# A change to a kernel

A Trainium2 kernel in raw Bass. Each change is traced through the code before it is run; then its result is given, and at the end why.

## The kernel

This version passes the check below. Parts that the changes do not touch are left out, as marked.

~~~python
import concourse.bass as bass
from concourse import mybir
from contextlib import ExitStack
import math
def lm_tower_kernel(
    nc: bass.Bass,
    tok_ids: bass.AP,
    var_ids: bass.AP,
    tok_table: bass.AP,
    fam_onehot: bass.AP,
    var_cols: bass.AP,
    var_int: bass.AP,
# ... lines 13 to 37 left out
):
# ... lines 39 to 42 left out
    P = 128
    BATCH, S = var_ids.shape
    JB = S // P
    NV, NF = fam_onehot.shape
    NG = 32
    IN, H = W1.shape
    D = W2.shape[1]
# ... lines 50 to 55 stand in the diff
    VW = NF + 4
    SEL = NF + NG
    CW = 2 + 2 * NF + 2 * NG
    GROUPS = N // 2
    TG = 3
    TILES = GROUPS * TG
    WR, AR, ER = 4, 6, 6
    BY_ACT = (2,5)
    ACC = JB * (1 + N - 2 * len(BY_ACT))
    LO, HI = 0.0001, 10.0
    MID, HALF = (HI + LO) / 2.0, (HI - LO) / 2.0
# ... lines 67 to 71 left out
    with ctx:
        def sb(name, shape, dt=f32):
            return ctx.enter_context(nc.sbuf_tensor(name, shape, dt))
        def sem(name):
            return ctx.enter_context(nc.semaphore(name))
        ident = sb("ident", [P, P])
        ident_bf = sb("ident_bf", [P, P], bf16)
        bidiag = sb("bidiag", [P, P + 1])
        before = sb("before", [P, P])
        ones = sb("ones", [P, P])
        shift = sb("shift", [P, P])
        edge = sb("edge", [P, P])
        avg = sb("avg", [P, P])
        avg_edge = sb("avg_edge", [P, P])
# ... lines 86 to 89 left out
        tok_sb = sb("tok_sb", [P, BATCH * JB], i32)
# ... lines 91 to 97 left out
        w1g = sb("w1g", [IN, H])
        b1_sb = sb("b1_sb", [H, 1])
        bias1 = sb("bias1", [H, 1])
        w2_sb = sb("w2_sb", [H + 1, D])
        scale_sb = sb("scale_sb", [H + 1, 1])
        abias_lo = sb("abias_lo", [P, N])
# ... lines 104 to 114 stand in the diff
        wq1_lo = sb("wq1_lo", [P, FF], bf16)
        wq1_hi = sb("wq1_hi", [DH, FF], bf16)
        w2raw = sb("w2raw", [P, FC, D])
        aw2_row = sb("aw2_row", [P, D])
        raw2_row = sb("raw2_row", [P, D])
        wq2 = sb("wq2", [P, FC, D], bf16)
# ... lines 121 to 126 left out
        aw1_col = sb("aw1_col", [P, FC])
        up_scale = sb("up_scale", [P, FC])
        up_bias = sb("up_bias", [P, FC])
        down_scale = sb("down_scale", [P, D])
        down_bias = sb("down_bias", [P, D])
        idx = sb("idx", [P, JB], i32)
        vid_b = sb("vid_b", [NV, S], i32)
        onehot = sb("onehot", [NV, S])
        feat = sb("feat", [P, JB, IN])
# ... lines 136 to 147 left out
        xhatT = sb("xhatT", [IN, S])
        hidT = sb("hidT", [H + 1, S])
        h0 = sb("h0", [P, JB, D])
        stat2 = sb("stat2", [P, JB, 6])
        mv2 = sb("mv2", [P, JB, 2])
        rstd2 = sb("rstd2", [P, JB])
# ... lines 154 to 160 stand in the diff
        soft = sb("soft", [P, JB, D])
        delta = sb("delta", [P, JB, D])
        junk = sb("junk", [P, JB, D])
        sumsq = sb("sumsq", [P, JB])
        rrms = sb("rrms", [P, JB])
        lnd = sb("lnd", [P, JB, 2 * P])
        root = sb("root", [P, JB, D])
# ... lines 168 to 170 left out
        lndT_lo = sb("lndT_lo", [P, S])
        lndT_hi = sb("lndT_hi", [P, S])
# ... lines 173 to 187 left out
        xqT = sb("xqT", [P, 2, S], bf16)
        up = sb("up", [P, FC, S])
        hq = sb("hq", [P, FC, S], bf16)
        h1b = sb("h1b", [P, JB, D])
        y = sb("y", [P, JB, D])
        v_ps = ctx.enter_context(nc.psum_tensor("v_ps", [P, 2, 512], f32))
# ... lines 194 to 199 stand in the diff
        k_ffn_step = sem("k_ffn_step")
        k_pool = sem("k_pool")
# ... lines 202 to 206 left out
        a_ready = sem("a_ready")
# ... lines 208 to 214 left out
        idx_done = sem("idx_done")
        gathered = sem("gathered")
# ... lines 217 to 219 left out
        mask_done = sem("mask_done")
# ... lines 221 to 225 left out
        xhat_done = sem("xhat_done")
# ... lines 227 to 231 left out
        h0_done = sem("h0_done")
        stat2_done = sem("stat2_done")
        rstd2_done = sem("rstd2_done")
        xn_done = sem("xn_done")
        xT_mm = sem("xT_mm")
# ... lines 237 to 242 stand in the diff
        sumsq_done = sem("sumsq_done")
        clamp_done = sem("clamp_done")
        bcur_done = sem("bcur_done")
        rrms_done = sem("rrms_done")
        delta_done = sem("delta_done")
        lnd_done = sem("lnd_done")
        root_done = sem("root_done")
        lndT_mm = sem("lndT_mm")
        lndT_done = sem("lndT_done")
        xin_mm = sem("xin_mm")
        xin_done = sem("xin_done")
        s_done = sem("s_done")
        skip_done = sem("skip_done")
        c_done = sem("c_done")
# ... lines 257 to 262 left out
        up_done = sem("up_done")
# ... lines 264 to 270 left out
        def after(eng, semaphore, value):
            if not isinstance(value, int) or value > 0:
                eng.wait_ge(semaphore, value)
        def let_pass(eng):
            eng.sem_inc(passed, 1)
        def passes(eng, body):
            body(-2, head=True, front=False, main=False, back=False)
            body(-1, head=True, front=True, main=False, back=False)
            body(0, head=True, front=True, main=True, back=False)
            body(1, head=True, front=True, main=True, back=True)
            with eng.Fori(2, BATCH - 2) as b:
                body(b, head=True, front=True, main=True, back=True)
            body(BATCH - 2, head=False, front=True, main=True, back=True)
            body(BATCH - 1, head=False, front=False, main=True, back=True)
# ... lines 285 to 294 stand in the diff
        @block.sync
# ... lines 296 to 302 stand in the diff
            const(gamma_sb[:, :], ln_gamma)
# ... lines 304 to 326 stand in the diff
                if head:
                    after(sp, onehot_done, b + 2)
                    sp.dma_start(vid_b[:, :], var_ids[bass.ds(b + 2, 1), :].broadcast_to([NV, S])).then_inc(vid_in, 16)
                if isinstance(b, int) and b == -2:
# ... lines 331 to 339 left out
            def store(row):
                sp.wait_ge(y_done, row + 1)
# ... lines 342 to 345 left out
            sp.wait_ge(stored, 16 * BATCH)
        @block.gpsimd
        def _(pool):
            made = [0]
            def const(ins):
                made[0] += 1
                ins.then_inc(k_pool, 1)
            def select_where(tile, width, base, fill, op=ALU.not_equal, step=-1, mult=1):
# ... lines 354 to 361 stand in the diff
            select_where(bidiag[:, :], P + 1, 0, 1.0)
            select_where(bidiag[:, :], P + 1, 1, 1.0)
            select_where(before[:, :], P, 0, 1.0, op=ALU.is_ge)
            select_where(shift[:, :], P, 1, 1.0)
            select_where(edge[:, :], P, -(P - 1), 1.0)
            select_where(avg[:, :], P, 0, 0.25)
# ... lines 368 to 371 left out
            const(pool.iota(col_id[:, :], pattern=[[1, NG]], base=0, channel_multiplier=0,
                            allow_small_or_imprecise_dtypes=True))
            assert made[0] == POOL_CONSTS
            pool.iota(feat[:, :, VW + NT], pattern=[[P, JB]], base=0, channel_multiplier=1,
                      allow_small_or_imprecise_dtypes=True).then_inc(k_pool, 1)
            pool.memset(minus_half[:, :], -0.5).then_inc(k_pool, 1)
# ... lines 378 to 384 stand in the diff
                let_pass(pool)
                pool.tensor_scalar(dst, var, scale, eps, ALU.mult, ALU.add).then_inc(done, 1)
                pool.wait_ge(done, value - 1)
                pool.tensor_tensor(dst, dst, minus_half[:, :], ALU.pow).then_inc(done, 1)
# ... lines 389 to 395 stand in the diff
                    pool.wait_ge(bcur_done, b + 1)
                    pool.wait_ge(s_done, b + 1)
                after(pool, v_ready, TILES * b + TG * (g - WR + 1))
# ... lines 399 to 407 left out
            def add_products(b, g):
# ... lines 409 to 412 left out
                for nn in range(2):
                    after(pool, prod_added, 2 * before_it + nn)
                    pool.tensor_tensor(acc[:, :, :], acc[:, :, :], prod[:, nn, :, :], ALU.add).then_inc(prod_added, 1)
            def body(b, head, front, main, back):
# ... lines 417 to 432 stand in the diff
                        power(rstd3[:, :], mv3[:, :, 1], LN_EPS, 1.0, rstd3_done, 3 * b - 1)
                        pool.wait_ge(rstd3_done, 3 * b - 1)
                        let_pass(pool)
                        pool.tensor_scalar(rstd3[:, :], rstd3[:, :], inv_a1[:, 0:1], None, ALU.mult).then_inc(rstd3_done, 1)
                    if back and k == 5:
                        after(pool, y_done, b - 1)
                        pool.tensor_tensor(h1b[:, :, :], h1[:, :, :],
                                           down_bias[:, :].unsqueeze(1).broadcast_to([P, JB, D]), ALU.add).then_inc(h1b_done, 1)
# ... lines 441 to 446 left out
                    if front and k == 12:
                        after(pool, acc_step, ACC * b + JB)
                        pool.wait_ge(xn_done, b + 2)
                        pool.tensor_tensor(skip0[:, :, :], xn[:, :, :],
                                           d_row[:, :].unsqueeze(1).broadcast_to([P, JB, D]), ALU.mult).then_inc(skip_done, 1)
# ... lines 452 to 461 left out
                    if back and k == 23:
                        pool.wait_ge(scaled, b)
                        after(pool, stored, 16 * (b - 1))
                        after(pool, h1b_done, b)
                        pool.tensor_tensor(y[:, :, :], xq_raw[:, :, :], h1b[:, :, :], ALU.add).then_inc(y_done, 1)
# ... lines 467 to 472 stand in the diff
            def make_abar(b, k):
                g, r = divmod(k, TG)
                tile = TILES * b + k
                after(act, scan_done, tile - AR + 1)
                if k == 0:
                    act.wait_ge(lndT_done, b + 1)
                src, bias = (lndT_lo, abias_lo[:, 2 * g + r:2 * g + r + 1]) if r < 2 else (lndT_hi, abias_hi[:, g:g + 1])
                nc.scalar.activation(abar[:, k % AR, :], src[:, :], ACT.Tanh, bias=bias, scale=-0.5).then_inc(a_ready, 1)
            def products(b, g):
                before_it = len(BY_ACT) * b + BY_ACT.index(g)
                act.wait_ge(c_done, 4 * b + 3)
                after(act, prod_added, 2 * before_it)
                for half in range(2):
                    act.wait_ge(eT_ready, 2 * (GROUPS * b + g) + half + 1)
                    for j in (2 * half, 2 * half + 1):
                        for nn in range(2):
# ... lines 489 to 495 stand in the diff
                        make_abar(b, ahead)
                    if front and ahead >= TILES:
                        make_abar(b + 1, ahead - TILES)
                    if main and k % TG == 1 and k // TG - 1 in BY_ACT:
                        products(b, k // TG - 1)
                    if front and k == 0:
                        act.wait_ge(xT_mm, b + 2)
                        nc.scalar.copy(xT_lo[:, :], side[:, 0, :])
# ... lines 504 to 521 stand in the diff
                        nc.scalar.activation(flat, flat, ACT.Ln, bias=1.0).then_inc(soft_log, 1)
                        nc.scalar.preload_act_table_set("gelu_and_others")
                    if head and k == 5:
                        act.wait_ge(var_mm, b + 3)
                        after(act, xhat_done, b + 2)
                        ps = side[:, 0, 0:JB * (VW + SEL)].rearrange("p (j f) -> p j f", j=JB)
                        nc.scalar.copy(feat[:, :, NT:NT + VW], ps[:, :, 0:VW])
                        nc.scalar.copy(select[:, :, :], ps[:, :, VW:VW + SEL]).then_inc(var_done, 1)
                    if front and k == 7:
                        act.wait_ge(soft_done, b + 2)
                        for j in range(JB):
                            last = nc.scalar.activation(junk[:, j, :], soft[:, j, :], ACT.Square, accum_out=sumsq[:, j:j + 1])
                        last.then_inc(sumsq_done, 1)
                    if back and k == 6:
                        act.wait_ge(xqT_mm, b)
                        nc.scalar.copy(xqT[:, 0, :], side_bf[:, 1, 0:S])
                        nc.scalar.copy(xqT[0:DH, 1, :], side_bf[0:DH, 1, S:2 * S]).then_inc(xqT_done, 1)
                    if back and k in UP_SLOT:
                        c, bank = UP_SLOT[k]
                        act.wait_ge(up_mm, FC * (b - 1) + c + 1)
                        if c == 0:
                            after(act, hq_done, 4 * (b - 1))
                        nc.scalar.activation(up[:, c, :], side[:, bank, :], ACT.Gelu, bias=up_bias[:, c:c + 1],
                                             scale=up_scale[:, c:c + 1]).then_inc(up_done, 1)
                    if back and k in (13, 17):
                        half = 0 if k == 13 else 1
# ... lines 548 to 571 stand in the diff
                    if head and k == 15:
                        act.wait_ge(hid_mm, b + 3)
                        nc.scalar.activation(hidT[0:H, :], side[0:H, 0, :], ACT.Gelu, bias=bias1[:, 0:1]).then_inc(hid_done, 1)
                    if head and k == 17:
                        act.wait_ge(h0_mm, b + 3)
# ... lines 577 to 587 stand in the diff
            dve.wait_ge(k_pool, POOL_ALL)
            dve.wait_ge(k_load, 16 * CONST_LOADS)
            nc.vector.tensor_copy(vintf[:, :], vint[:, :]).then_inc(k_step, 1)
# ... lines 591 to 602 left out
            nc.vector.tensor_tensor(bias1[:, :], side[0:H, 0, 0:1], b1_sb[:, :], ALU.add).then_inc(k_made, 1)
            dve.wait_ge(k_made, 1)
            def scan(b, k):
                tile = TILES * b + k
                dve.wait_ge(v_ready, tile + 1)
                dve.wait_ge(a_ready, tile + 1)
# ... lines 609 to 630 left out
            def statistics(src, stat, mv, done, value):
                for j in range(JB):
                    last = nc.vector.bn_stats(stat[:, j, :], src[:, j, :])
                last.then_inc(done, 1)
                dve.wait_ge(done, value - 1)
                let_pass(dve)
                for j in range(JB):
                    last = nc.vector.bn_aggr(mv[:, j, :], stat[:, j, :])
                last.then_inc(done, 1)
            def prepare_ffn(part):
                def link(ins):
                    prepared[0] += 1
                    ins.then_inc(k_ffn_step, 1)
                    dve.wait_ge(k_ffn_step, prepared[0])
                if part == 0:
                    dve.wait_ge(k_ffn_load, 16 * FFN_LOADS)
                    link(nc.vector.reciprocal(raw2_row[:, :], aw2_row[:, :]))
                    link(nc.vector.reduce_sum(a1[:, :], aa1_row[:, :], axis=AXX))
                    link(nc.vector.reduce_sum(a2[:, :], aa2_row[:, :], axis=AXX))
                    link(nc.vector.tensor_scalar(a1[:, :], a1[:, :], 1.0 / D, None, ALU.mult))
                    link(nc.vector.tensor_scalar(a2[:, :], a2[:, :], 1.0 / FF, None, ALU.mult))
                    link(nc.vector.reciprocal(inv_a1[:, :], a1[:, :]))
                    link(nc.vector.reciprocal(inv_a2[:, :], a2[:, :]))
                    link(nc.vector.tensor_scalar(cap[:, :], inv_a2[:, :], 10.0, QP, ALU.mult, ALU.min))
                    link(nc.vector.tensor_scalar(up_scale[:, :], aw1_col[:, :], a1[:, 0:1], None, ALU.mult))
                    link(nc.vector.tensor_scalar(down_scale[:, :], aw2_row[:, :], a2[:, 0:1], None, ALU.mult))
                if part == 1:
                    link(nc.vector.reciprocal(aw1_row[:, :], aw1_row[:, :]))
                if part in (2, 3, 4):
                    raw, inv, quant = (
                        (wraw_lo[:, :], aw1_row[:, :], wq1_lo[:, :]),
                        (wraw_hi[:, :], aw1_row[0:DH, :], wq1_hi[:, :]),
                        (w2raw[:, :, :], raw2_row[:, :].unsqueeze(1).broadcast_to([P, FC, D]), wq2[:, :, :]))[part - 2]
                    link(nc.vector.tensor_tensor(raw, raw, inv, ALU.mult))
                    link(nc.vector.tensor_scalar(raw, raw, QP, QN, ALU.min, ALU.max))
                    nc.vector.tensor_scalar(quant, raw, MAGIC, MAGIC, ALU.add, ALU.subtract).then_inc(k_ffn, 1)
            prepared = [0]
            def body(b, head, front, main, back):
                for k in range(TILES):
                    if main:
                        scan(b, k)
                        if k >= TG and k % TG == 2:
# ... lines 673 to 682 stand in the diff
                    if head and k == 0:
                        dve.wait_ge(vid_in, 16 * (b + 3))
                        nc.vector.tensor_scalar(onehot[:, :], vid_b[:, :], row_id[:, 0:1], None, ALU.is_equal).then_inc(onehot_done, 1)
# ... lines 686 to 688 left out
                    if main and k == 3:
                        after(dve, acc_step, ACC * b)
                        dve.wait_ge(c_done, 4 * b + 2)
                        nc.vector.tensor_copy(c_cur[:, :, :], c_next[:, :, :]).then_inc(c_done, 1)
                        nc.vector.reduce_sum(kappa[:, :], cb[:, :, :], axis=AXX).then_inc(c_done, 1)
                        dve.wait_ge(c_done, 4 * b + 4)
# ... lines 695 to 698 left out
                    if front and k == 6:
                        dve.wait_ge(soft_log, 3 * (b + 2))
                        nc.vector.scalar_tensor_tensor(soft[:, :, :], z[:, :, :], 0.0, soft[:, :, :], ALU.max,
                                                       ALU.add).then_inc(soft_done, 1)
                    if back and k == 5:
                        dve.wait_ge(rstd3_done, 3 * b)
                        after(dve, y_done, b - 1)
                        for j in range(JB):
                            last = nc.vector.tensor_scalar(xq_raw[:, j, :], h1[:, j, :], mv3[:, j, 0:1], rstd3[:, j:j + 1],
                                                           ALU.subtract, ALU.mult)
                        last.then_inc(xq_done, 1)
# ... lines 710 to 713 left out
                    if head and k == 7:
                        dve.wait_ge(idx_done, b + 3)
                        nc.vector.tensor_scalar(special[:, :], idx[:, :], 3.0, None, ALU.is_ge).then_inc(mask_done, 1)
                        dve.wait_ge(mask_done, 3 * (b + 2) + 1)
                        dve.wait_ge(gathered, 16 * JB * (b + 3))
                        after(dve, cum_mm, b + 2)
                        nc.vector.scalar_tensor_tensor(run[:, :, 0], feat[:, :, 0], 0.0, special[:, :],
                                                       ALU.is_gt, ALU.mult).then_inc(mask_done, 1)
                        dve.wait_ge(mask_done, 3 * (b + 2) + 2)
                        nc.vector.tensor_tensor(run[:, :, 1], feat[:, :, 1], run[:, :, 0], ALU.mult).then_inc(mask_done, 1)
# ... lines 724 to 793 left out
                    if head and k == 22:
                        dve.wait_ge(rstd2_done, 2 * (b + 3))
                        for j in range(JB):
                            last = nc.vector.tensor_scalar(xn[:, j, :], h0[:, j, :], mv2[:, j, 0:1], rstd2[:, j:j + 1],
                                                           ALU.subtract, ALU.mult)
                        last.then_inc(xn_done, 1)
            passes(dve, body)
        @block.tensor
        def _(pe):
            pe.wait_ge(k_pool, POOL_ALL)
            pe.wait_ge(k_load, 16 * CONST_LOADS)
            nc.tensor.matmul(side[0:H, 0, 0:1], w1_sb[:, :], beta_sb[:, :], start=True, stop=True).then_inc(k_bias, 1)
            pe.wait_ge(k_made, 1)
            def weigh(b, k):
# ... lines 808 to 812 left out
                for j in range(JB):
                    cols = P + 1 if j < JB - 1 else P
                    last = nc.tensor.matmul(v_ps[:, k % 2, j * P:j * P + cols], w[:, g % WR, j, r, :], bidiag[:, 0:cols],
                                            start=(j == 0), stop=(j == JB - 1), skip_group_check=True)
                last.then_inc(v_ready, 1)
            def turn(b, g):
                for half in range(2):
                    if g - 1 in BY_ACT:
                        pe.wait_ge(prod_ready, 2 * (len(BY_ACT) * b + BY_ACT.index(g - 1)) + half + 1)
                    else:
                        after(pe, acc_step, ACC * b + (steps_before(g) if g else 0) - JB * (1 - half))
                    if half == 0:
                        pe.wait_ge(scan_done, TILES * b + TG * (g + 1))
                    for r in range(TG):
                        for j in (2 * half, 2 * half + 1):
                            dst = (e_ps[:, j, r * D:r * D + P] if r < 2
                                   else e_ps[:, j, 0:2 * D].rearrange("p (a d) -> p a d", a=2)[:, :, P:D])
                            last = nc.tensor.transpose(dst, e[:, (TG * g + r) % ER, j * P:(j + 1) * P], ident[:, :])
                    last.then_inc(eT_ready, 1)
            def up_matmul(b, c, bank):
# ... lines 833 to 839 stand in the diff
                    if back and k == 0:
                        turn(b - 1, GROUPS - 1)
                    if k not in (1, 4, 7, 10, 13, 16, 19, 22) and main and k + 2 < TILES:
                        weigh(b, k + 2)
                    if k not in (1, 4, 7, 10, 13, 16, 19, 22) and front and k + 2 >= TILES:
                        weigh(b + 1, k + 2 - TILES)
                    if front and k == 0:
                        pe.wait_ge(xn_done, b + 2)
                        after(pe, lndT_done, b + 1)
                        after(pe, scaled, b - 1)
                        for j in range(JB):
                            nc.tensor.transpose(side[:, 0, j * P:(j + 1) * P], xn[:, j, 0:P], ident[:, :])
                        for j in range(JB):
                            last = nc.tensor.transpose(side[0:DH, 1, j * P:(j + 1) * P], xn[:, j, P:D], ident[:, :])
# ... lines 854 to 870 stand in the diff
                        pe.wait_ge(onehot_done, b + 3)
                        if front:
                            pe.wait_ge(soft_log, 3 * (b + 1) + 1)
                        for j in range(JB):
                            last = nc.tensor.matmul(side[:, 0, j * (VW + SEL):(j + 1) * (VW + SEL)],
                                                    onehot[:, j * P:(j + 1) * P], var_table[:, :], start=True, stop=True)
                        last.then_inc(var_mm, 1)
                    if back and k == 6:
                        pe.wait_ge(xq_done, 3 * b)
                        pe.wait_ge(k_ffn, 3)
                        if front:
                            pe.wait_ge(soft_log, 3 * (b + 1) + 1)
                        else:
                            pe.wait_ge(lndT_done, BATCH)
# ... lines 885 to 887 left out
                        for j in range(JB):
                            last = nc.tensor.transpose(side_bf[0:DH, 1, S + j * P:S + (j + 1) * P], xq[:, j, P:D], ident_bf[:, :])
                        last.then_inc(xqT_mm, 1)
# ... lines 891 to 906 left out
                    if front and k == 10:
                        if head:
                            pe.wait_ge(cum_done, 3 * (b + 3))
                        if back:
                            pe.wait_ge(up_done, FC * (b - 1) + 2)
                        for a in range(2):
                            nc.tensor.matmul(side[:, a, 0:2 * D], avg[:, :], xn[:, 2 * a:2 * a + 2, :], start=True, stop=False,
                                             skip_group_check=True)
                        nc.tensor.matmul(side[:, 0, D:2 * D], avg_edge[:, :], xn[:, 0, :], start=False, stop=True,
# ... lines 916 to 921 stand in the diff
                        pe.wait_ge(up_done, FC * (b - 1) + 2)
                        up_matmul(b, *UP_SLOT[k])
                    if head and k == 14:
                        pe.wait_ge(xhat_done, b + 3)
# ... lines 926 to 932 stand in the diff
                        last.then_inc(xhatT_mm, 1)
                    if head and k == 15:
                        pe.wait_ge(xhatT_done, b + 3)
                        let_pass(pe)
                        nc.tensor.matmul(side[0:H, 0, :], w1g[:, :], xhatT[:, :], start=True, stop=True).then_inc(hid_mm, 1)
                    if back and k in (14, 16):
                        pe.wait_ge(up_done, FC * (b - 1) + (4 if k == 14 else 5))
                        up_matmul(b, *UP_SLOT[k])
                    if head and k == 17:
                        pe.wait_ge(hid_done, b + 3)
                        if back:
                            pe.wait_ge(up_done, FC * b)
                        for j in range(JB):
# ... lines 946 to 962 stand in the diff
                            pe.wait_ge(lndT_done, b + 2)
                        for j in range(JB):
                            for c in range(FC):
                                last = nc.tensor.matmul(side[:, j // 2, (j % 2) * D:(j % 2 + 1) * D], hq[:, c, j * P:(j + 1) * P],
                                                        wq2[:, c, :], start=(c == 0), stop=(c == FC - 1))
                        last.then_inc(down_mm, 1)
# ... lines 969 to 974 left out
def kernel(**inputs):
# ... lines 976 to 987 left out
    arrays = dict(
        tok_ids=lanes(_np.asarray(inputs["x"])), var_ids=_np.asarray(inputs["itok_BS_0_511"]),
        tok_table=_np.stack([t["token_" + n] for n in ("has_int", "log_norm", "signed_norm", "is_zero", "is_one", "is_pow2")], 1),
# ... lines 991 to 994 left out
        tok_scale=t["scale"].reshape(1, 1),
        A_log_lo=A_log[:128], A_log_hi=_np.concatenate([A_log[128:, 0::2], A_log[128:, 1::2]], 0),
        D_param=row(a["D_param"]), W_bc=a["W_bc"], W_dt=a["W_dt"], W_dtp=a["W_dtp"], b_dt=row(a["b_dt"]),
        rms_scale=row(a["rms_scale"]),
# ... lines 999 to 1010 left out
~~~

## The check

Each version is built for the chip and then run in the instruction-level simulator with its race detector on. The run must end, and the outputs must be finite and agree with the reference within bounds. A version can fail by a data race, a semaphore race, a deadlock, NaN or inf, wrong values, a read of memory that it has not written, or a refusal by the build. The simulator fills memory that was never written with NaN and refuses most reads of bytes that still belong to an earlier tile.

## Change 1, to the kernel above

~~~diff
--- before.py
+++ after.py
@@ -50,6 +50,7 @@
     DH = D - P
     N = A_log_lo.shape[1]
     R = W_dt.shape[1]
+    XR = -(-(2 * N + R) // 32) * 32
     FF = ffn_w1T.shape[1]
     FC = FF // P
     NT = 6
@@ -104,11 +105,9 @@
         abias_hi = sb("abias_hi", [P, N // 2])
         d_row = sb("d_row", [P, D])
         rms_row = sb("rms_row", [P, D])
-        wbc_lo = sb("wbc_lo", [P, 2 * N])
-        wbc_hi = sb("wbc_hi", [DH, 2 * N])
-        wdt_lo = sb("wdt_lo", [P, R])
-        wdt_hi = sb("wdt_hi", [DH, R])
-        wdtp = sb("wdtp", [H + 1, D])
+        wx_lo = sb("wx_lo", [P, XR])
+        wx_hi = sb("wx_hi", [DH, XR])
+        wdtp = sb("wdtp", [XR + 1, D])
         wraw_lo = sb("wraw_lo", [P, FF])
         wraw_hi = sb("wraw_hi", [DH, FF])
         aw1_row = sb("aw1_row", [P, FF])
@@ -154,7 +153,7 @@
         xn = sb("xn", [P, JB, D])
         xT_lo = sb("xT_lo", [P, S])
         xT_hi = sb("xT_hi", [DH, S])
-        dtT = sb("dtT", [H + 1, S])
+        bcdtT = sb("bcdtT", [XR + 1, S])
         bc = sb("bc", [P, JB, 2 * N])
         b_cur = sb("b_cur", [P, JB, N])
         z = sb("z", [P, JB, D])
@@ -194,6 +193,7 @@
         e_ps = ctx.enter_context(nc.psum_tensor("e_ps", [P, JB, 512], f32))
         side = ctx.enter_context(nc.psum_tensor("side", [P, 2, 512], f32))
         side_bf = side[:, :, :].bitcast(bf16)
+        k_tok = sem("k_tok")
         k_load = sem("k_load")
         k_step = sem("k_step")
         passed = sem("passed")
@@ -237,6 +237,7 @@
         xT_done = sem("xT_done")
         dtbc_mm = sem("dtbc_mm")
         dtbc_done = sem("dtbc_done")
+        bc_done = sem("bc_done")
         pre_mm = sem("pre_mm")
         soft_log = sem("soft_log")
         soft_done = sem("soft_done")
@@ -285,10 +286,11 @@
             body(BATCH, head=False, front=False, main=False, back=True)
         def steps_before(g):
             return JB * (1 + 2 * (g - sum(o < g for o in BY_ACT)))
-        CONST_LOADS = 24
+        CONST_LOADS = 23
         FFN_LOADS = 7
-        PREPARE = [2, 8, 14, 15, 21]
-        POOL_CONSTS = 23
+        PREPARE = {(-2, 8): 0, (-2, 16): 1, (-1, 2): 2, (-1, 3): 3, (-1, 4): 4}
+        POOL_ZEROS = 3
+        POOL_CONSTS = 24
         POOL_ALL = POOL_CONSTS + 4
         UP_SLOT = {8: (0, 1), 9: (1, 1), 12: (2, 0), 13: (3, 1), 14: (4, 1), 16: (5, 1)}
         block = ctx.enter_context(nc.Block())
@@ -296,7 +298,7 @@
         def _(sp):
             def const(dst, src):
                 sp.dma_start(dst, src).then_inc(k_load, 16)
-            const(tok_sb[:, :], tok_ids)
+            sp.dma_start(tok_sb[:, :], tok_ids).then_inc(k_tok, 16)
             const(var_table[:, 0:NF], fam_onehot)
             const(var_table[:, NF:VW], var_cols)
             const(vint[:, :], var_int)
@@ -304,23 +306,11 @@
             const(beta_sb[:, :], ln_beta)
             const(w1_sb[:, :], W1)
             const(b1_sb[:, :], b1)
-            const(w2_sb[0:H, :], W2)
-            const(w2_sb[H:H + 1, :], b2)
-            const(scale_sb[:, :], tok_scale[0:1, :].broadcast_to([H + 1, 1]))
-            const(abias_lo[:, :], A_log_lo)
-            const(abias_hi[:, :], A_log_hi)
-            const(d_row[:, :], D_param[0:1, :].broadcast_to([P, D]))
-            const(rms_row[:, :], rms_scale[0:1, :].broadcast_to([P, D]))
-            const(wbc_lo[:, :], W_bc[0:P, :])
-            const(wbc_hi[:, :], W_bc[P:D, :])
-            const(wdt_lo[:, :], W_dt[0:P, :])
-            const(wdt_hi[:, :], W_dt[P:D, :])
-            sp.wait_ge(k_pool, POOL_CONSTS)
-            const(wdtp[0:R, :], W_dtp)
-            const(wdtp[H:H + 1, :], b_dt)
-            const(aw1_col[:, :], alpha_w1_col)
-            const(up_bias[:, :], ffn_b1)
-            const(down_bias[:, :], ffn_b2[0:1, :].broadcast_to([P, D]))
+            sp.wait_ge(k_pool, POOL_ZEROS)
+            const(wx_lo[:, 0:2 * N], W_bc[0:P, :])
+            const(wx_hi[:, 0:2 * N], W_bc[P:D, :])
+            const(wdtp[2 * N:2 * N + R, :], W_dtp)
+            const(wdtp[XR:XR + 1, :], b_dt)
             def ffn_const(dst, src):
                 sp.dma_start(dst, src).then_inc(k_ffn_load, 16)
             def body(b, head, front, main, back):
@@ -354,8 +344,23 @@
                 pool.wait_ge(k_pool, made[0])
                 const(pool.affine_select(out=tile, in_=tile, compare_op=op, fill=fill, base=base,
                                          pattern=[[step, width]], channel_multiplier=mult))
+            def gather(b):
+                after(pool, mask_done, 3 * (b + 2))
+                pool.tensor_copy(idx[:, :], tok_sb[:, bass.ds((b + 2) * JB, JB)]).then_inc(idx_done, 1)
+                after(pool, xhat_done, b + 2)
+                pool.wait_ge(idx_done, b + 3)
+                let_pass(pool)
+                for j in range(JB):
+                    pool.indirect_dma_start(
+                        out=feat[:, j, 0:NT], out_offset=None, in_=tok_table,
+                        in_offset=bass.IndirectOffsetOnAxis(ap=idx[:, j:j + 1], axis=0)).then_inc(gathered, 16)
+            for tile in (wx_lo, wx_hi, wdtp):
+                const(pool.memset(tile[:, :], 0.0))
+            assert made[0] == POOL_ZEROS
+            pool.wait_ge(k_tok, 16)
+            gather(-2)
             for tile, value in ((ident, 0.0), (ident_bf, 0.0), (bidiag, 0.0), (before, 0.0), (ones, 1.0),
-                                (shift, 0.0), (edge, 0.0), (avg, 0.0), (avg_edge, 0.0), (wdtp, 0.0), (dtT, 0.0)):
+                                (shift, 0.0), (edge, 0.0), (avg, 0.0), (avg_edge, 0.0)):
                 const(pool.memset(tile[:, :], value))
             select_where(ident[:, :], P, 0, 1.0)
             select_where(ident_bf[:, :], P, 0, 1.0)
@@ -378,7 +383,7 @@
             pool.wait_ge(k_pool, POOL_CONSTS + 2)
             pool.memset(hidT[H:H + 1, :], 1.0).then_inc(k_pool, 1)
             pool.wait_ge(k_pool, POOL_CONSTS + 3)
-            pool.memset(dtT[H:H + 1, :], 1.0).then_inc(k_pool, 1)
+            pool.memset(bcdtT[XR:XR + 1, :], 1.0).then_inc(k_pool, 1)
             pool.wait_ge(k_pool, POOL_ALL)
             pool.wait_ge(k_load, 16 * CONST_LOADS)
             def power(dst, var, eps, scale, done, value):
@@ -389,7 +394,7 @@
             def build_w(b, g):
                 slot = g % WR
                 if g == 0:
-                    pool.wait_ge(dtbc_done, b + 1)
+                    pool.wait_ge(bc_done, b + 1)
                     after(pool, w_ready, GROUPS * b)
                     let_pass(pool)
                     pool.tensor_copy(b_cur[:, :, :], bc[:, :, 0:N]).then_inc(bcur_done, 1)
@@ -417,16 +422,8 @@
                 for k in range(TILES):
                     if main and k % TG == 2 and k < TILES - 2 * TG:
                         build_w(b, k // TG + 2)
-                    if head and k == 0:
-                        after(pool, mask_done, 3 * (b + 2))
-                        pool.tensor_copy(idx[:, :], tok_sb[:, bass.ds((b + 2) * JB, JB)]).then_inc(idx_done, 1)
-                        after(pool, xhat_done, b + 2)
-                        pool.wait_ge(idx_done, b + 3)
-                        let_pass(pool)
-                        for j in range(JB):
-                            pool.indirect_dma_start(
-                                out=feat[:, j, 0:NT], out_offset=None, in_=tok_table,
-                                in_offset=bass.IndirectOffsetOnAxis(ap=idx[:, j:j + 1], axis=0)).then_inc(gathered, 16)
+                    if head and k == 0 and not (isinstance(b, int) and b == -2):
+                        gather(b)
                     if back and k == 4:
                         pool.wait_ge(k_ffn, 3)
                         pool.wait_ge(stat3_done, 2 * b)
@@ -467,6 +464,21 @@
             passes(pool, body)
         @block.scalar
         def _(act):
+            def const(dst, src):
+                act.dma_start(dst, src).then_inc(k_load, 16)
+            const(w2_sb[0:H, :], W2)
+            const(w2_sb[H:H + 1, :], b2)
+            const(scale_sb[:, :], tok_scale[0:1, :].broadcast_to([H + 1, 1]))
+            const(abias_lo[:, :], A_log_lo)
+            const(abias_hi[:, :], A_log_hi)
+            const(d_row[:, :], D_param[0:1, :].broadcast_to([P, D]))
+            const(rms_row[:, :], rms_scale[0:1, :].broadcast_to([P, D]))
+            const(aw1_col[:, :], alpha_w1_col)
+            const(up_bias[:, :], ffn_b1)
+            const(down_bias[:, :], ffn_b2[0:1, :].broadcast_to([P, D]))
+            act.wait_ge(k_pool, POOL_ZEROS)
+            const(wx_lo[:, 2 * N:2 * N + R], W_dt[0:P, :])
+            const(wx_hi[:, 2 * N:2 * N + R], W_dt[P:D, :])
             act.wait_ge(k_pool, POOL_ALL)
             act.wait_ge(k_load, 16 * CONST_LOADS)
             act.wait_ge(k_made, 1)
@@ -489,7 +501,27 @@
                             n = 2 * g + nn
                             last = nc.scalar.mul(prod[:, nn, j, :], e_ps[:, j, nn * D:(nn + 1) * D], c_cur[:, j, n:n + 1])
                     last.then_inc(prod_ready, 1)
+            def clamp(b):
+                act.wait_ge(delta_done, b + 2)
+                nc.scalar.activation(delta[:, :, :], delta[:, :, :], ACT.Tanh, bias=-MID / HALF,
+                                     scale=1.0 / HALF).then_inc(clamp_done, 1)
+                nc.scalar.preload_act_table_set("natural_log_exp_and_others")
+                act.wait_ge(clamp_done, b + 2)
+                after(act, lndT_mm, b + 1)
+                nc.scalar.activation(lnd[:, :, 0:D], delta[:, :, :], ACT.Ln, bias=MID, scale=HALF)
+                nc.scalar.activation(lnd[:, :, D:2 * P], delta[:, :, P:D], ACT.Ln, bias=MID,
+                                     scale=HALF).then_inc(lnd_done, 1)
+                act.wait_ge(lnd_done, b + 2)
+                after(act, s_done, b + 1)
+                nc.scalar.activation(root[:, :, :], lnd[:, :, 0:D], ACT.Exp, scale=0.5).then_inc(root_done, 1)
+                nc.scalar.preload_act_table_set("gelu_and_others")
+            def copy_lndT(b):
+                act.wait_ge(lndT_mm, b + 2)
+                after(act, a_ready, TILES * (b + 1))
+                nc.scalar.copy(lndT_lo[:, :], side[:, 0, :])
+                nc.scalar.copy(lndT_hi[:, :], side[:, 1, :]).then_inc(lndT_done, 1)
             def body(b, head, front, main, back):
+                first_front = isinstance(b, int) and b == -1
                 for k in range(TILES):
                     ahead = k + 4
                     if main and ahead < TILES:
@@ -504,18 +536,19 @@
                         nc.scalar.copy(xT_hi[:, :], side[0:DH, 1, :]).then_inc(xT_done, 1)
                     if front and k == 2:
                         act.wait_ge(dtbc_mm, b + 2)
-                        nc.scalar.copy(dtT[0:R, :], side[0:R, 0, :])
-                        after(act, bcur_done, b + 1)
-                        after(act, c_done, 4 * b + 2)
-                        nc.scalar.copy(bc[:, :, :], side[:, 1, 0:JB * 2 * N].rearrange("p (j n) -> p j n", j=JB)).then_inc(dtbc_done, 1)
+                        nc.scalar.copy(bcdtT[0:XR, :], side[0:XR, 0, :]).then_inc(dtbc_done, 1)
                     if front and k == 3:
                         act.wait_ge(pre_mm, b + 2)
                         flat = soft[:, :, :].rearrange("p (a j) d -> p a (j d)", a=2)
+                        after(act, bcur_done, b + 1)
+                        after(act, c_done, 4 * b + 2)
+                        nc.scalar.copy(bc[:, :, :], side[:, 0, 2 * D:2 * D + JB * 2 * N].rearrange(
+                            "p (j n) -> p j n", j=JB)).then_inc(bc_done, 1)
                         after(act, delta_done, b + 1)
+                        nc.scalar.copy(z[:, :, :].rearrange("p (a j) d -> p a (j d)", a=2), side[:, :, 0:2 * D])
+                        nc.scalar.activation(flat, side[:, :, 0:2 * D], ACT.Abs).then_inc(soft_log, 1)
                         let_pass(act)
                         nc.scalar.preload_act_table_set("natural_log_exp_and_others")
-                        nc.scalar.copy(z[:, :, :].rearrange("p (a j) d -> p a (j d)", a=2), side[:, :, 0:2 * D])
-                        nc.scalar.activation(flat, side[:, :, 0:2 * D], ACT.Abs).then_inc(soft_log, 1)
                         act.wait_ge(soft_log, 3 * (b + 1) + 1)
                         nc.scalar.activation(flat, flat, ACT.Exp, scale=-1.0).then_inc(soft_log, 1)
                         act.wait_ge(soft_log, 3 * (b + 1) + 2)
@@ -548,24 +581,17 @@
                         part = up[:, half * (FC // 2):(half + 1) * (FC // 2), :]
                         act.wait_ge(up_done, FC * (b - 1) + (half + 1) * (FC // 2))
                         nc.scalar.mul(part, part, inv_a2[:, 0:1]).then_inc(hq_scaled, 1)
-                    if front and k == 11:
-                        act.wait_ge(delta_done, b + 2)
-                        nc.scalar.activation(delta[:, :, :], delta[:, :, :], ACT.Tanh, bias=-MID / HALF,
-                                             scale=1.0 / HALF).then_inc(clamp_done, 1)
-                        nc.scalar.preload_act_table_set("natural_log_exp_and_others")
-                        act.wait_ge(clamp_done, b + 2)
-                        after(act, lndT_mm, b + 1)
-                        nc.scalar.activation(lnd[:, :, 0:D], delta[:, :, :], ACT.Ln, bias=MID, scale=HALF)
-                        nc.scalar.activation(lnd[:, :, D:2 * P], delta[:, :, P:D], ACT.Ln, bias=MID,
-                                             scale=HALF).then_inc(lnd_done, 1)
-                        act.wait_ge(lnd_done, b + 2)
-                        after(act, s_done, b + 1)
-                        nc.scalar.activation(root[:, :, :], lnd[:, :, 0:D], ACT.Exp, scale=0.5).then_inc(root_done, 1)
-                        nc.scalar.preload_act_table_set("gelu_and_others")
+                    if front and k == 10 and first_front:
+                        clamp(b)
                     if front and k == 10:
                         act.wait_ge(xin_mm, b + 2)
                         nc.scalar.copy(xin[:, :, :].rearrange("p (a j) d -> p a (j d)", a=2),
                                        side[:, :, 0:2 * D]).then_inc(xin_done, 1)
+                    if front and k == 11:
+                        if first_front:
+                            copy_lndT(b)
+                        else:
+                            clamp(b)
                     if head and k == 14:
                         act.wait_ge(xhatT_mm, b + 3)
                         nc.scalar.copy(xhatT[:, :], side[0:IN, 0, :]).then_inc(xhatT_done, 1)
@@ -577,11 +603,8 @@
                         after(act, skip_done, 2 * (b + 2))
                         nc.scalar.copy(h0[:, :, :].rearrange("p (a j) d -> p a (j d)", a=2),
                                        side[:, :, 0:2 * D]).then_inc(h0_done, 1)
-                    if front and k == 19:
-                        act.wait_ge(lndT_mm, b + 2)
-                        after(act, a_ready, TILES * (b + 1))
-                        nc.scalar.copy(lndT_lo[:, :], side[:, 0, :])
-                        nc.scalar.copy(lndT_hi[:, :], side[:, 1, :]).then_inc(lndT_done, 1)
+                    if front and k == 19 and not first_front:
+                        copy_lndT(b)
             passes(act, body)
         @block.vector
         def _(dve):
@@ -673,10 +696,10 @@
                             accumulate(b, k // TG - 1)
                     if back and k == 2:
                         accumulate(b - 1, GROUPS - 1)
-                    if isinstance(b, int) and b == -1 and k in PREPARE:
-                        prepare_ffn(PREPARE.index(k))
+                    if isinstance(b, int) and (b, k) in PREPARE:
+                        prepare_ffn(PREPARE[b, k])
                     if main and k == 0:
-                        dve.wait_ge(dtbc_done, b + 1)
+                        dve.wait_ge(bc_done, b + 1)
                         after(dve, c_done, 4 * b)
                         nc.vector.tensor_copy(c_next[:, :, :], bc[:, :, N:2 * N]).then_inc(c_done, 1)
                         nc.vector.tensor_tensor(cb[:, :, :], bc[:, :, 0:N], bc[:, :, N:2 * N], ALU.mult).then_inc(c_done, 1)
@@ -833,7 +856,21 @@
                 nc.tensor.matmul(side[:, bank, :], wq1_lo[:, c * P:(c + 1) * P], xqT[:, 0, :], start=True, stop=False)
                 nc.tensor.matmul(side[:, bank, :], wq1_hi[:, c * P:(c + 1) * P], xqT[0:DH, 1, :], start=False,
                                  stop=True).then_inc(up_mm, 1)
+            def turn_lnd(b, head):
+                pe.wait_ge(lnd_done, b + 2)
+                if isinstance(b, int) and b == -1:
+                    pe.wait_ge(xin_done, b + 2)
+                elif head:
+                    pe.wait_ge(h0_done, b + 3)
+                else:
+                    pe.wait_ge(up_done, FC * b)
+                for j in range(JB):
+                    nc.tensor.transpose(side[:, 0, j * P:(j + 1) * P], lnd[:, j, 0:P], ident[:, :])
+                for j in range(JB):
+                    last = nc.tensor.transpose(side[:, 1, j * P:(j + 1) * P], lnd[:, j, P:2 * P], ident[:, :])
+                last.then_inc(lndT_mm, 1)
             def body(b, head, front, main, back):
+                first_front = isinstance(b, int) and b == -1
                 for k in range(TILES):
                     if main and k and k % TG == 0:
                         turn(b, k // TG - 1)
@@ -854,17 +891,17 @@
                         last.then_inc(xT_mm, 1)
                     if front and k == 2:
                         pe.wait_ge(xT_done, b + 2)
-                        nc.tensor.matmul(side[0:R, 0, :], wdt_lo[:, :], xT_lo[:, :], start=True, stop=False)
-                        nc.tensor.matmul(side[0:R, 0, :], wdt_hi[:, :], xT_hi[:, :], start=False, stop=True)
-                        for j in range(JB):
-                            dst = side[:, 1, j * 2 * N:(j + 1) * 2 * N]
-                            nc.tensor.matmul(dst, xT_lo[:, j * P:(j + 1) * P], wbc_lo[:, :], start=True, stop=False)
-                            last = nc.tensor.matmul(dst, xT_hi[:, j * P:(j + 1) * P], wbc_hi[:, :], start=False, stop=True)
+                        nc.tensor.matmul(side[0:XR, 0, :], wx_lo[:, :], xT_lo[:, :], start=True, stop=False)
+                        last = nc.tensor.matmul(side[0:XR, 0, :], wx_hi[:, :], xT_hi[:, :], start=False, stop=True)
                         last.then_inc(dtbc_mm, 1)
                     if front and k == 3:
                         pe.wait_ge(dtbc_done, b + 2)
-                        for j in range(JB):
-                            last = nc.tensor.matmul(side[:, j // 2, (j % 2) * D:(j % 2 + 1) * D], dtT[:, j * P:(j + 1) * P],
+                        let_pass(pe)
+                        for j in range(JB):
+                            nc.tensor.transpose(side[:, 0, 2 * D + j * 2 * N:2 * D + (j + 1) * 2 * N],
+                                                bcdtT[0:2 * N, j * P:(j + 1) * P], ident[0:2 * N, 0:2 * N])
+                        for j in range(JB):
+                            last = nc.tensor.matmul(side[:, j // 2, (j % 2) * D:(j % 2 + 1) * D], bcdtT[:, j * P:(j + 1) * P],
                                                     wdtp[:, :], start=True, stop=True)
                         last.then_inc(pre_mm, 1)
                     if head and k == 5:
@@ -916,6 +953,8 @@
                                          skip_group_check=True)
                         nc.tensor.matmul(side[:, 1, 0:2 * D], avg_edge[:, :], xn[:, 1:3, :], start=False, stop=True,
                                          skip_group_check=True).then_inc(xin_mm, 1)
+                    if front and k == 11 and first_front:
+                        turn_lnd(b, head)
                     if back and k in (12, 13):
                         if front:
                             pe.wait_ge(xin_done, b + 2)
@@ -926,7 +965,7 @@
                         if back:
                             pe.wait_ge(up_done, FC * (b - 1) + 3)
                         elif front:
-                            pe.wait_ge(xin_done, b + 2)
+                            pe.wait_ge(lndT_done if first_front else xin_done, b + 2)
                         let_pass(pe)
                         for j in range(JB):
                             last = nc.tensor.transpose(side[0:IN, 0, j * P:(j + 1) * P], xhat[:, j, :], ident[:, :])
@@ -946,17 +985,8 @@
                             last = nc.tensor.matmul(side[:, j // 2, (j % 2) * D:(j % 2 + 1) * D], hidT[:, j * P:(j + 1) * P],
                                                     w2_sb[:, :], start=True, stop=True)
                         last.then_inc(h0_mm, 1)
-                    if front and k == 19:
-                        pe.wait_ge(lnd_done, b + 2)
-                        if head:
-                            pe.wait_ge(h0_done, b + 3)
-                        else:
-                            pe.wait_ge(up_done, FC * b)
-                        for j in range(JB):
-                            nc.tensor.transpose(side[:, 0, j * P:(j + 1) * P], lnd[:, j, 0:P], ident[:, :])
-                        for j in range(JB):
-                            last = nc.tensor.transpose(side[:, 1, j * P:(j + 1) * P], lnd[:, j, P:2 * P], ident[:, :])
-                        last.then_inc(lndT_mm, 1)
+                    if front and k == 19 and not first_front:
+                        turn_lnd(b, head)
                     if back and k == 21:
                         pe.wait_ge(hq_done, 4 * b)
                         if front:
~~~

### Trace

**Step 1. Hunks in order.**
- `XR` is added, `2N+R` rounded up to 32.
- `wbc_*`/`wdt_*` become `wx_lo`/`wx_hi`; `wdtp` gets `XR+1` rows.
- `dtT` becomes `bcdtT [XR+1, S]`.
- Semaphores `k_tok` and `bc_done` are added.
- `CONST_LOADS` is 23, `POOL_CONSTS` 24, `POOL_ZEROS` 3, and `PREPARE` is a dict.
- SP: the token load uses `k_tok`, and part of the constants move to ACT.
- Pool: `gather` is a function, three zero memsets come first, `gather(-2)` is early, the ones row sits in `bcdtT`, and `build_w` waits on `bc_done`.
- ACT: it issues constant DMAs; `clamp` and `copy_lndT` are functions; `bc` is copied at k=3 from side bank 0; pass -1 runs the clamp at k=10 and the lnd copy at k=11.
- DVE: FFN preparation is earlier, and `bc_done` is waited on.
- PE: one merged projection, transposes of B/C at k=3, `turn_lnd` at k=11 in pass -1, and a changed wait at k=14.

**Step 2. Sizes.** `lnd` holds `D:2 * P` filled from `P:D`, so D=192 and DH=64. Slots reach 23 and `side[0:H, 0, :]` takes S=512, so JB=4, N=16, TILES=24. R is not printed. XR is `2N+R` rounded up to 32, and `wdtp` has `XR+1` rows. The slice `2 * D : 2 * D + JB * 2 * N` is 384 to 512, which ends exactly at the 2 KiB bank.

**Step 3. Do the counts match?** Loads on SP: var_table twice, vint, gamma, beta, w1, b1 = 7, then wx twice, wdtp, b_dt = 11. ACT: w2, b2, scale, abias twice, d_row, rms_row, aw1_col, up_bias, down_bias = 10, then wx twice = 12. The total is 23. All printed waits on `k_load` ask for the full 16·23, so two queues sharing it cannot satisfy a partial wait. Pool constants: the old 23 was 11 memsets plus 12 others; the new count is 3+9+12 = 24. Both asserts hold.

**Step 4. Zeroing against DMA.** The memsets of wx_lo, wx_hi and wdtp are Pool's increments 1 to 3 of `k_pool`. SP and ACT each do `wait_ge(k_pool, POOL_ZEROS)` before writing those tiles. SP writes wx columns 0:32 and ACT columns 32:32+R, which are disjoint. The Pool memsets wait for nothing, so no cycle forms. wdtp rows 32:32+R and row XR arrive after the zeros; rows 0:32 stay zero, so B and C do not leak into dt. The padding columns of wx are zero, so bcdtT rows above 2N+R are finite zeros, not NaN. PE waits for both full counts before use.

**Step 5. Early gather.** `pool.wait_ge(k_tok, 16)` covers tok_sb. For b=-2 the mask and xhat waits are zero and skipped; the copy makes idx_done 1, and `wait_ge(idx_done, b + 3)` asks 1. Four indirect DMAs write `feat[:, j, 0:NT]`. The later `pool.iota(feat[:, :, VW + NT], ...)` writes another column. DVE at k=7 waits `idx_done` 1 and `gathered` 64. Body(-2) skips the gather; body(-1) asks mask_done 3 as before. Each occurs once.

**Step 6. Merged projection.** PE k=2 writes side[0:XR, 0] after `xT_done`, whose increment sits on the second ACT copy, so both banks have been read. K is 128 then 64, with start then stop. ACT copies XR rows, giving `dtbc_done`. Row XR was set to ones by Pool within `POOL_ALL`.

**Step 7. PE k=3.** It waits `dtbc_done`, so bank 0 is free; bank 1 was last read by the xT_hi copy behind `xT_done`. A transpose of [32,128] with a 32×32 identity gives [128,32], fp32 into columns 384+32j. Could the following `start=True` matmuls in bank 0 destroy these values? The Trainium skill's PSUM page says the first-matmul flag clears the bits over the bank and not the data, and the dt matmuls write columns 0:384 only. Nothing accumulates afterwards. The data stays readable. Token and feature order match `bc[:, j, n]`.

**Step 8. bc and its users.** ACT k=3 waits `pre_mm`, then `bcur_done >= b+1` and `c_done >= 4b+2`: Pool's and DVE's last reads of the old bc. For b=-1 these are 0 and -2, skipped; at b=0 they are 1 and 2, from Pool's first `build_w` and DVE's k=0 work. The DVE work needs abar and v tiles made ahead in the previous pass, so no loop. Consumers of pass b wait `bc_done` b+1, incremented in pass b-1. PE reuses side at k=5 and k=6 after `soft_log` 3(b+1)+1, which rides on the Abs. That Abs follows the bc and z copies in ACT's strict FIFO, so those reads are covered.

**Step 9. Moved table preload.** Abs and copy now run before the switch to the log/exp set. The skill's ScalarE page lists abs and copy as present in every set. `delta_done` still stands before z and soft are overwritten.

**Step 10. bcdtT reuse.** The next ACT write waits the next `dtbc_mm`, after PE's k=3 reads in program order, and ACT has already waited `pre_mm`.

**Step 11. Pass -1, k=10 and 11.** ACT: `clamp` waits `delta_done` 1, yields lnd_done 1, then copies xin after `xin_mm` 1, then waits `lndT_mm` 1. PE: k=10 issues xin_mm, k=11 waits lnd_done 1 and xin_done 1, then transposes into both banks. The order is clamp, xin copy, turn, copy; no cycle here. Does DVE's delta need xin_done first? Lines 724 to 793 are left out. The printed chain is soft (k=6), sumsq (ACT k=7), rrms, delta; it names nothing from ACT k=10 onwards. Nothing printed closes a cycle.

**Step 12. Side after the early turn.** PE k=14 waits `lndT_done` 1 in pass -1, covering both banks; back is false, so no up matmuls intervene. k=15 and k=17 follow on xhatT_done and hid_done. The removed k=19 took an `h0_done` wait with it. Pass 0, k=0 overwrites side after `xn_done` 2, and xn comes from `rstd2_done` 4, statistics of h0, which need that h0 copy. The chain orders it transitively. `make_abar(0, 0)` at k=20 wants lndT_done 1, already there.

**Step 13. FFN preparation.** The keys (-2,8), (-2,16), (-1,2..4) are visited in part order, so `prepared[0]` stays in step with `k_ffn_step`. Part 0 waits 16·7 on `k_ffn_load`, issued by SP under b=-2; those lines are left out, but the visible SP waits before them are zero. aw1_col is within k_load. The SBUF change is a few hundred bytes per partition at most.

**Step 14. Weighing.** No fault was met. The riskiest new access is the B/C transposes sharing bank 0 with the dt matmuls; disjoint columns close their values, and the Abs increment closes reuse. The remaining risk is the unprinted DVE order before delta in pass -1. The forecast is that the version passes.

Verdict before the run: it passes the check (chance of passing: 86 in 100).

### Result

The version passed the check.

## Why change 1 passed

A near version deadlocked:

~~~text
DeadlockException: Deadlock detected!
simulate(): machine quiescent with 10 timeline(s) still parked — deadlock:
  Core 0: ACT waits for PE, PE waits for ACT.
  The program has branches, so an instruction said to be still to come may never run.
  Core 0: ACT is stuck at I-879 (TensorCopy, kernel.py:597): xhatT_mm (Sem131) is 2 and must be >= 3. PE I-3806 (Matmult, kernel.py:970) would add 1, but comes 4 instructions after I-3802, where PE is stuck; 2 more instructions would add to it.
[cut]
~~~

From that version to this one:

~~~diff
--- before.py
+++ after.py
@@ -897,4 +897,5 @@
                     if front and k == 3:
                         pe.wait_ge(dtbc_done, b + 2)
+                        let_pass(pe)
                         for j in range(JB):
                             nc.tensor.transpose(side[:, 0, 2 * D + j * 2 * N:2 * D + (j + 1) * 2 * N],
@@ -965,5 +966,5 @@
                             pe.wait_ge(up_done, FC * (b - 1) + 3)
                         elif front:
-                            pe.wait_ge(lndT_done, b + 2)
+                            pe.wait_ge(lndT_done if first_front else xin_done, b + 2)
                         let_pass(pe)
                         for j in range(JB):
~~~

The fragile place is PE's slot 14, whose transposes overwrite `side` bank 0. Its `elif front` branch serves two passes, b=-1 and b=0, since `back` is false in both. They need different guards. In pass -1 `turn_lnd` runs at k=11, so `lndT_done` must reach 1 before bank 0 is reused. In pass 0 the turn comes only at k=19, and the last earlier reader is the `xin` copy, so `xin_done` at 2 is right. The line `pe.wait_ge(lndT_done if first_front else xin_done, b + 2)` gives each its own.

The near version waited for `lndT_done` in both. At b=0 that asks for 2, but the second increment follows PE's own `turn_lnd` five slots later and ACT's copy after it. The message fits: ACT needs `xhatT_mm` at 3, which is `b + 3` for b=0, and PE is stuck four instructions before the Matmult that adds it. The part naming PE's own semaphore is cut, so `lndT_done` there is likely, though the code gives the cycle by itself. The rule comes from the code: an in-order engine cannot wait on an increment that depends on its own later instruction.

The other differing line, an added `let_pass(pe)` at k=3, is not needed to explain this cycle.

On a chip. No chip run of this version is shown, and a pass in the simulator leaves that open.

The trace in hindsight. The forecast was right. No step decided the delicate point: step 12 checked the k=14 wait for pass -1 only, and never pass 0, where the branch must ask `xin_done` for 2 and where the near version locked. Step 14 named the shared bank as the main risk instead; its values do hold by disjoint columns.

Step 13 is false in "the visible SP waits before them are zero": `sp.wait_ge(k_pool, POOL_ZEROS)` precedes them and asks for 3. It is met by Pool's three unguarded memsets, so nothing changes.

Step 11 rested on left-out DVE lines before `delta_done`, and step 13 on left-out FFN loads; the pass settles both doubts as to deadlock. The counts 23 and 24 recount correctly.

To carry over. When the first pass of a software pipeline runs a stage in an earlier slot, evaluate every reworded wait in each peeled pass that shares its branch, and check that the awaited increment does not depend on a later instruction of the waiting engine.
